# A change to a kernel

A Trainium2 kernel in raw Bass. Each change is traced through the code before it is run; then its result is given, and at the end why.

## The inputs

The reference program's inputs, by name, type and shape:

~~~text
x: float32 [4, 32, 128, 128]
L0_conv_filters: float32 [24, 2, 15, 15]
L0_conv_w1: float32 [32, 768]
L0_conv_b1: float32 [32]
L1_conv_weight: float32 [32, 32, 5, 5]
L2_conv_w1: float32 [32, 128]
L2_conv_b1: float32 [128]
L2_conv_w2: float32 [128, 288]
L2_conv_b2: float32 [288]
L3_conv_weights1: float32 [32, 32, 16, 16]
~~~

## The kernel

This version passes the check below. Parts that the changes do not touch are left out, as marked.

~~~python
import math
from contextlib import ExitStack
import numpy as np
import concourse.bass as bass
from concourse import mybir
from concourse.alu_op_type import AluOpType as ALU
F32 = mybir.dt.float32
F16 = mybir.dt.float16
ACT = mybir.ActivationFunctionType
AX = mybir.AxisListType
ABSMAX = bass.bass_isa.ReduceOp.absmax
B, C, H, W = 4, 32, 128, 128
P = 128
HR, WR = H // 2, W // 2
NPIX = HR * WR
SO = 24
KF = 15
M0 = 4 * SO
TINY = 1e-30
EPS = 1e-5
PADW = WR + 8
ROW = 2 * PADW
# ... lines 23 to 28 left out
NG = B * NQ
SLOTS = 4
# ... lines 31 to 45 stand in the diff
    with es:
        def sb(name, shape, dt=F32, stack=es):
            return stack.enter_context(nc.sbuf_tensor(name, shape, dt))
        def sem(name):
            return es.enter_context(nc.semaphore(name))
        X = sb("X", [P, B * NPIX])
        cst = sb("cst", [P, CONST_COLS])
        yscale = sb("yscale", [P, 1])
        lwh = sb("lwh", [P, K1, P], F16)
        lwl = sb("lwl", [P, K1, P], F16)
        lscale = sb("lscale", [P, 1])
        bst = sb("bst", [P, B * NCH, 6])
        mv = sb("mv", [P, B, 2])
        mom = sb("mom", [P, B, 2])
        red = sb("red", [P, B, 2])
        var = sb("var", [P, B])
        std = sb("std", [P, B])
        rstd = sb("rstd", [P, B])
        shift = sb("shift", [P, B])
# ... lines 65 to 70 left out
        wmax = sb("wmax", [P, 2])
        wall = sb("wall", [P, 2])
        wrec = sb("wrec", [P, 2])
        wload = sb("wload", [P, NPAIR * 3 * P])
# ... lines 75 to 79 left out
        fws = sb("fws", [P, 4, M0], F32, s0)
        fwh = sb("fwh", [P, 4, M0], F16, s0)
        fwl = sb("fwl", [P, 4, M0], F16, s0)
        w1h = sb("w1h", [P, NPAIR, 3, P], F16, s0)
        w1l = sb("w1l", [P, NPAIR, 3, P], F16, s0)
        w1x = sb("w1x", [P, 2, 2, P], F16, s0)
        HL = sb("HL", [P, HR, 2, PADW], F16, s0)
# ... lines 87 to 93 left out
        t32 = sb("t32", [P, NPIX], F32, s1)
        PH = sb("PH", [P, 2, 2, PR1, PC1], F16, s1)
# ... lines 96 to 105 stand in the diff
        krec = sb("krec", [P, 1], F32, s2)
        kscale = sb("kscale", [P, B], F32, s2)
        W2 = sb("W2", [P, K2 * 4, C], F32, s2)
        W2h = sb("W2h", [P, 2, K2, P], F16, s2)
        W2l = sb("W2l", [P, 2, K2, P], F16, s2)
# ... lines 111 to 116 left out
        G = sb("G", [P, 2, B * C], F32, s3)
        XX = sb("XX", [P, 2, B, 2, C], F32, s3)
        WW = sb("WW", [P, 2, C, 2, C], F32, s3)
        R = sb("R", [P, 2, B, C], F32, s3)
        LL = sb("LL", [P, 4, B, 4, C], F32, s3)
# ... lines 122 to 126 left out
        pc = es.enter_context(nc.psum_tensor("pc", [P, 4, CHUNK], F32))
        py = es.enter_context(nc.psum_tensor("py", [P, 2, CHUNK], F32))
        pn = es.enter_context(nc.psum_tensor("pn", [P, CHUNK], F32))
# ... lines 130 to 135 stand in the diff
        const_in = sem("const_in")
        xt_in = [sem(f"xt_in{b}") for b in range(B)]
        fw_in = sem("fw_in")
        w1_in = sem("w1_in")
# ... lines 140 to 145 left out
        frow_ready = sem("frow_ready")
        fcol_ready = sem("fcol_ready")
# ... lines 148 to 153 stand in the diff
        patch_in = [sem(f"patch_in{i}") for i in range(SLOTS)]
        conv_done = sem("conv_done")
# ... lines 156 to 172 left out
        x1_done = sem("x1_done")
        norm_ready = sem("norm_ready")
# ... lines 175 to 182 stand in the diff
        hid_ready = sem("hid_ready")
        k_sum = sem("k_sum")
        kmax_ready = sem("kmax_ready")
        kall_ready = sem("kall_ready")
# ... lines 187 to 201 left out
        inv_out = sem("inv_out")
# ... lines 203 to 219 stand in the diff
                    plane = 2 * pr + pcol
# ... lines 221 to 223 left out
                    sp.dma_start(planes_ap[:, plane, 0:top], flat[:, 0:top]).then_inc(zeros_out, 16)
                    sp.dma_start(planes_ap[:, plane, end:PLANE], flat[:, 0:PLANE - end]).then_inc(zeros_out, 16)
            sp.wait_ge(zeros_out, 16 * 8)
            sp.wait_ge(w1_split, 1)
            sp.dma_start(wload[:, 0:K1 * P], lw).then_inc(lw_in, 16)
            for b in range(B):
                sp.wait_ge(planes_out, (b + 1) * 64)
                with sp.Fori(0, NQ) as q:
                    with sp.Fori(0, CQ) as cq:
                        for s in range(SLOTS):
                            sp.wait_ge(conv_done, q * STEPS + cq * BODY
                                       + (b * NQ * STEPS + 3 * (s // 2 - 1) + AHEAD))
                            for plane in range(4):
# ... lines 237 to 240 left out
                                sp.dma_start(dst, src).then_inc(patch_in[s], 16)
            sp.wait_ge(y_out, 1 + NG)
            for b in range(B):
                if b >= 2:
                    sp.wait_ge(x1_done, b - 1)
                sp.dma_start(xin[:, b % 2, :], xn[:, b * NPIX:(b + 1) * NPIX]).then_inc(xn_in[b % 2], 16)
# ... lines 247 to 253 stand in the diff
            for s in range(4):
                sp.dma_start(bas[:, s, :], basis[s]).then_inc(bas_in[s], 16)
            for s in range(2):
                sp.dma_start(ibas[:, s, :, :], ibasis[s]).then_inc(ibas_in[s], 16)
            with sp.Fori(1, TT // 4) as t4:
                for s in range(4):
                    sp.wait_ge(spec_tile, 4 * t4 + (s - 3))
# ... lines 261 to 271 left out
        def _(gp):
            steps = [0]
            def link(ins):
                steps[0] += 1
                ins.then_inc(p_chain, 1)
                gp.wait_ge(p_chain, steps[0])
            nc.gpsimd.memset(HL[:, :, :, :], 0.0).then_inc(zeros_set, 1)
            nc.gpsimd.memset(zero16[:, :], 0.0)
# ... lines 280 to 287 stand in the diff
                hi = HL[:, :, 0, 4:4 + WR]
                lo = HL[:, :, 1, 4:4 + WR]
                if b == 0:
# ... lines 291 to 296 stand in the diff
                    link(nc.gpsimd.tensor_tensor(lo, xb3, hi, ALU.subtract))
                for a in range(2):
                    for e in range(2):
                        plane = 2 * (1 - a) + (1 - e)
                        at = (3 + a) * ROW - (1 - e)
                        g = 2 * a + e
# ... lines 303 to 315 stand in the diff
                n = WL[:, kt, 1, :].rearrange("p (o i) -> p o i", i=C)
                link(nc.gpsimd.tensor_tensor(WW[:, kt, :, 0, :], a, n, ALU.add))
                link(nc.gpsimd.tensor_tensor(WW[:, kt, :, 1, :], a, n, ALU.subtract))
            nc.gpsimd.tensor_scalar(WW[:, :, :, :, :].rearrange("p k o t i -> p (k o t i)"),
                                    WW[:, :, :, :, :].rearrange("p k o t i -> p (k o t i)"),
                                    0.5, None, ALU.mult).then_inc(ww_ready, 1)
            gp.wait_ge(ww_ready, 1)
            gp.wait_ge(XX_ready, 2)
            for b in range(B):
                nc.gpsimd.tensor_tensor(
                    prod[:, b, :, :], WW[:, 1, :, :, :].rearrange("p o t i -> p o (t i)"),
                    XX[:, 1, b, :, :].rearrange("p t i -> p (t i)").unsqueeze(1).broadcast_to([P, C, 2 * C]),
                    ALU.mult).then_inc(prod_ready, 1)
        @block.scalar
        def _(act):
# ... lines 331 to 337 stand in the diff
                                     ACT.Square).then_inc(square_done, 1)
                act.wait_ge(power_done, t + 1)
                nc.scalar.activation(mag[:, k % 2, :], power[:, k % 2, :], ACT.Sqrt).then_inc(mag_done, 1)
            def group_out(g):
                act.wait_ge(y_ready, g + 1)
                nc.scalar.activation(X[:, bass.ds(g * (2 * CHUNK), 2 * CHUNK)],
                                     py[:, :, :].rearrange("p h n -> p (h n)"), ACT.Identity,
                                     bias=cc("b1"), scale=yscale[:, 0:1]).then_inc(y_out, 1)
# ... lines 346 to 380 stand in the diff
                    act.wait_ge(xT_done, 2 * t2 + (s + 1 + 2))
                    nc.scalar.activation(xT[:, s, :], py[:, s, :], ACT.Identity).then_inc(xT_out, 1)
        @block.vector
        def _(ve):
            steps = [0]
            def link(ins):
                steps[0] += 1
                ins.then_inc(v_chain, 1)
                ve.wait_ge(v_chain, steps[0])
            def batch_stats(b):
                for i in range(NCH):
                    last = nc.vector.bn_stats(bst[:, i, :], X[:, b * NPIX + i * CHUNK:b * NPIX + (i + 1) * CHUNK])
                link(last)
            def aggregate(to, n):
                for i in range(n):
                    last = nc.vector.bn_aggr(to[:, i, :], bst[:, i * NCH:(i + 1) * NCH, :].rearrange("p n s -> p (n s)"))
                link(last)
            def moments_of(mv, n):
# ... lines 399 to 414 stand in the diff
                    ins.then_inc(done, 1)
# ... lines 416 to 429 stand in the diff
            for i in range(4):
                last = nc.vector.tensor_copy(frow[0:1, i * SO:(i + 1) * SO], fall[0:1, :])
            link(last)
            for j in range(2):
# ... lines 434 to 436 left out
                last = nc.vector.tensor_copy(frows[0:1, 2, 64 + j * 32:96 + j * 32], frow[0:1, 0:32])
            last.then_inc(frow_ready, 1)
            link(nc.vector.tensor_tensor(
                fws[:, :, :].rearrange("p g (x s) -> p (g x) s", s=SO),
                fws[:, :, :].rearrange("p g (x s) -> p (g x) s", s=SO),
# ... lines 442 to 448 stand in the diff
            ve.wait_ge(zeros_out, 16 * 8)
            link(nc.vector.tensor_copy(HL[:, :, 0, 4:4 + WR], xb3))
            nc.vector.tensor_tensor(HL[:, :, 1, 4:4 + WR], xb3, HL[:, :, 0, 4:4 + WR], ALU.subtract).then_inc(staged, 1)
            ve.wait_ge(fcol_ready, 1)
            link(nc.vector.tensor_copy(fcol[:, :], pw[:, 0:3]))
            ve.wait_ge(w1_in, 16)
            w1s = wload[:, :].rearrange("p (n t m) -> p n t m", n=NPAIR, t=3)
            for i in range(3):
                last = nc.vector.tensor_scalar(w1s[:, :, i, :], w1s[:, :, i, :], fcol[:, i:i + 1], None, ALU.mult)
            link(last)
            nc.vector.tensor_reduce(wmax[:, 0:1], wload[:, :], AX.X, ALU.max,
# ... lines 460 to 474 stand in the diff
                    pair = k // 3
                    ve.wait_ge(w1x_free, g * NPAIR + cq * 2 + (pair + 1))
                    for i, wt in enumerate((w1h, w1l)):
                        nc.vector.tensor_copy(w1x[:, pair, i, :],
                                              wt[:, bass.ds(cq * 2 + pair, 1), 2, :].rearrange("p o m -> p (o m)")
                                              ).then_inc(w1x_ready, 1)
                ve.wait_ge(square_done, t + 1)
                nc.vector.tensor_tensor(power[:, k % 2, :], sq[:, k % 2, 0, :], sq[:, k % 2, 1, :],
                                        ALU.add).then_inc(power_done, 1)
                ve.wait_ge(mag_done, t + 1)
                nc.vector.tensor_copy(mhl[:, k % 3, 0, :], mag[:, k % 2, :]).then_inc(mag_hi, 1)
                ve.wait_ge(mag_hi, t + 1)
                nc.vector.tensor_tensor(mhl[:, k % 3, 1, :], mag[:, k % 2, :], mhl[:, k % 3, 0, :],
                                        ALU.subtract).then_inc(maghl_done, 1)
            def group_stats(g):
                ve.wait_ge(y_out, g + 2)
                for i in range(2):
# ... lines 492 to 521 stand in the diff
                xb = X[:, b * NPIX:(b + 1) * NPIX]
                nc.vector.tensor_tensor(xb, xb, xin[:, b % 2, :], ALU.add).then_inc(x1_done, 1)
# ... lines 524 to 561 stand in the diff
                link(nc.vector.tensor_copy(rows[:, :, HR + 2, 1:1 + WR], rows[:, :, 2, 1:1 + WR]))
                nc.vector.tensor_copy(rows[:, :, :, 0], rows[:, :, :, 1])
# ... lines 564 to 566 left out
                nc.vector.tensor_copy(rows[:, :, :, WR + 2], rows[:, :, :, 2]).then_inc(padded, 1)
            def filters(k):
                b = JOBS[k][1]
                if b == 0:
                    ve.wait_ge(v_in, 32)
# ... lines 572 to 587 stand in the diff
                    W2[:, :, :], kk[:, :].unsqueeze(2).broadcast_to([P, 4 * K2, C]),
                    cc("chan").unsqueeze(1).broadcast_to([P, 4 * K2, C]), ALU.mult))
# ... lines 590 to 592 left out
                nc.vector.tensor_tensor(W2l[:, b % 2, :, :].rearrange("p s m -> p (s m)"), flat, fh,
                                        ALU.subtract).then_inc(filters_ready, 1)
# ... lines 595 to 615 stand in the diff
            finish_norm(LASTJOB, B)
            with ve.Fori(0, TT // 2) as t2:
                for s in range(2):
                    ve.wait_ge(xT_done, 2 * t2 + (s + 1))
                    for b in range(B):
                        last = nc.vector.tensor_scalar(xg[:, s, b, :], X[:, bass.ds(t2 * (2 * P) + (b * NPIX + s * P), P)],
# ... lines 622 to 665 left out
            for n in range(NCH):
                for b in range(B):
                    i = n * B + b
                    ve.wait_ge(inv_done, i + 1)
                    xc = X[:, b * NPIX + n * CHUNK:b * NPIX + (n + 1) * CHUNK]
                    nc.vector.tensor_tensor(xc, xc, pc[:, i % 4, :], ALU.add).then_inc(inv_out, 1)
# ... lines 672 to 697 stand in the diff
                slot = [(2 * pair + j) % SLOTS for j in range(2)]
# ... lines 699 to 730 left out
            def zeros(to, start, stop):
                return nc.tensor.matmul(to, zero16[:, :], zero16[:, :].unsqueeze(1).broadcast_to([P, 4, P]),
                                        start=start, stop=stop)
            def step(g, cq, s, ahead=True):
                if ahead:
                    pe.wait_ge(square_done, g * STEPS + cq * BODY + (s + 1))
                    conv(s + 2, g * CQ + cq + (s + 2) // BODY)
                mix(g, cq, s)
# ... lines 739 to 742 left out
            def close_sum():
                for h in range(2):
                    last = zeros(py[:, h, :], False, True)
# ... lines 746 to 751 stand in the diff
                    for s in range(BODY):
                        step(g, cq, s)
# ... lines 754 to 756 left out
            with pe.Fori(0, CQ - 1) as cq:
                for s in range(BODY):
                    step(g, cq, s)
# ... lines 760 to 790 stand in the diff
                    pe.wait_ge(v_in, 32)
# ... lines 792 to 810 stand in the diff
                pe.wait_ge(xg_ready, t + 1)
                for b in range(B):
                    last = nc.tensor.transpose(py[:, s % 2, b * P:(b + 1) * P], xg[:, s % 2, b, :], cc("ident"))
                last.then_inc(xT_done, 1)
# ... lines 815 to 842 left out
            for n in range(NCH):
                pe.wait_ge(ibas_in[n % 2], 16 * (n // 2 + 1))
                for b in range(B):
# ... lines 846 to 848 left out
                    for m in range(4):
                        last = nc.tensor.matmul(pc[:, i % 4, :], LL[:, m, b, :, :].rearrange("p g o -> p (g o)"),
# ... lines 851 to 858 stand in the diff
        at += n
    return where, at
CONST_AT, CONST_COLS = _const_columns()
def _shape_constants():
    p = np.arange(P)
    chan, ph = p % C, p // C
    parts = {}
# ... lines 866 to 870 left out
    m = np.arange(MODES * MODES)
    minus = (-(m // MODES)) % MODES * MODES + (-(m % MODES)) % MODES
# ... lines 873 to 884 stand in the diff
    parts["taps"] = taps.reshape(P, -1)
    k1, k2 = (m // MODES).reshape(2, P), (m % MODES).reshape(2, P)
    for name, f in (("cosw", np.cos), ("sinw", np.sin)):
        table = [[f(2 * math.pi * (k1[kt] * (g // 2) + k2[kt] * (g % 2)) / H) / H for g in range(4)] for kt in range(2)]
        parts[name] = np.array(table).transpose(2, 0, 1).reshape(P, 8)
# ... lines 890 to 914 left out
def _mix(w):
    one = np.zeros((C, 4, SO, 4, C), w.dtype)
    for g in range(4):
        one[:, g, :, g, :] = w.reshape(C, C, SO).transpose(1, 2, 0)
    rows = one.reshape(NPAIR, 2, M0, P).transpose(1, 2, 0, 3)
# ... lines 920 to 922 left out
    out[:64, :, 2] = rows[:, 64:].reshape(64, NPAIR, P)
# ... lines 924 to 938 stand in the diff
def _modes(w):
    n = np.roll(np.flip(w, (-2, -1)), (1, 1), (-2, -1))
    return [np.ascontiguousarray(v.transpose(2, 3, 1, 0)).reshape(2, P, C * C) for v in (w, n)]
def kernel(x, L0_conv_filters, L0_conv_w1, L0_conv_b1, L1_conv_weight, L2_conv_w1, L2_conv_b1, L2_conv_w2,
# ... lines 943 to 945 left out
    x = np.asarray(x)
# ... lines 947 to 953 stand in the diff
    basis, ibasis = _bases()
    w3, w3n = _modes(np.asarray(L3_conv_weights1))
    arrays = {
        "xt": _phases(x.transpose(0, 1, 3, 2)),
        "xn": _phases(x),
        "fw": _filters(np.asarray(L0_conv_filters)),
# ... lines 960 to 967 stand in the diff
        "basis": basis,
# ... lines 969 to 978 left out
~~~

## The check

Each version is built for the chip and then run in the instruction-level simulator with its race detector on. The run must end, and the outputs must be finite and agree with the reference within bounds. A version can fail by a data race, a semaphore race, a deadlock, NaN or inf, wrong values, a read of memory that it has not written, or a refusal by the build. The simulator fills memory that was never written with NaN and refuses most reads of bytes that still belong to an earlier tile.

## Change 1, to the kernel above

~~~diff
--- before.py
+++ after.py
@@ -31,15 +31,18 @@
 CQ = C // SLOTS
 CHUNK = 512
 NCH = NPIX // CHUNK
-K1 = 16
-K2 = 9
+K1 = 9
+K2 = 6
+TAPS = 9
+TILES = {1: [(i, 7) for i in range(0, 63, 7)] + [(63, 2)],
+         2: [(i, 8) for i in range(0, 64, 8)] + [(64, 1)]}
 PR1, PC1 = HR + 3, WR + 4
 MODES = 16
 NPAIR = C // 2
 STEPS = 3 * NPAIR
 BODY = 3 * SLOTS // 2
 AHEAD = BODY
-BANKS = 4
+FREE = 10
 TT = NPIX // P
 def build(nc, xt, xn, fw, w1, lw, v1, v2, w3, w3n, const, basis, ibasis, out):
     es = ExitStack()
@@ -96,10 +99,10 @@
         s1.close()
         s2 = ExitStack()
         v1s = sb("v1s", [C, P], F32, s2)
-        v2s = sb("v2s", [P, K2, P], F32, s2)
+        v2s = sb("v2s", [P, TAPS, P], F32, s2)
         hid = sb("hid", [P, 1], F32, s2)
         pool = sb("pool", [P, 2], F32, s2)
-        k9 = sb("k9", [P, K2], F32, s2)
+        k9 = sb("k9", [P, TAPS], F32, s2)
         kk = sb("kk", [P, K2 * 4], F32, s2)
         kmax = sb("kmax", [P, 1], F32, s2)
         kall = sb("kall", [P, 1], F32, s2)
@@ -130,6 +133,8 @@
         pw = es.enter_context(nc.psum_tensor("pw", [P, CHUNK], F32))
         planes = nc.dram_tensor("planes", [P, 4, PLANE], F16)
         planes_ap = planes.ap()
+        def bank(i):
+            return pc[:, i % 4, :] if i < 8 else py[:, i - 8, :]
         def cc(name):
             at, n = CONST_AT[name]
             return cst[:, at:at + n]
@@ -148,6 +153,8 @@
         fw_split = sem("fw_split")
         wmax_ready = sem("wmax_ready")
         wall_ready = sem("wall_ready")
+        wrec_ready = sem("wrec_ready")
+        w1_hi = sem("w1_hi")
         w1_split = sem("w1_split")
         lw_split = sem("lw_split")
         staged = sem("staged")
@@ -175,8 +182,10 @@
         border_clear = sem("border_clear")
         hi_done = sem("hi_done")
         padded = sem("padded")
-        chunk_done = sem("chunk_done")
-        chunk_out = sem("chunk_out")
+        tile_done = sem("tile_done")
+        tile_out = sem("tile_out")
+        lo_done = sem("lo_done")
+        lw_scale = sem("lw_scale")
         v_in = sem("v_in")
         pool_ready = sem("pool_ready")
         hid_sum = sem("hid_sum")
@@ -203,17 +212,19 @@
         saved = sem("saved")
         v_chain = sem("v_chain")
         p_chain = sem("p_chain")
-        LASTJOB = 2 + 2 * B
+        JOB1 = 3
+        LASTJOB = JOB1 + 2 * B
         JOBS = [(1, b) for b in range(B)] + [(2, b) for b in range(B)]
+        TILES_BEFORE = [sum(len(TILES[layer]) for layer, _ in JOBS[:k]) for k in range(2 * B + 1)]
         block = es.enter_context(nc.Block())
         @block.sync
         def _(sp):
+            sp.dma_start(fws[:, :, :].rearrange("p g m -> p (g m)"), fw).then_inc(fw_in, 16)
+            sp.dma_start(X[:, 0:NPIX], xt[:, 0:NPIX]).then_inc(xt_in[0], 16)
             sp.dma_start(cst[:, :], const).then_inc(const_in, 16)
-            sp.dma_start(fws[:, :, :].rearrange("p g m -> p (g m)"), fw).then_inc(fw_in, 16)
-            for b in range(B):
+            sp.dma_start(wload[:, :], w1).then_inc(w1_in, 16)
+            for b in range(1, B):
                 sp.dma_start(X[:, b * NPIX:(b + 1) * NPIX], xt[:, b * NPIX:(b + 1) * NPIX]).then_inc(xt_in[b], 16)
-                if b == 0:
-                    sp.dma_start(wload[:, :], w1).then_inc(w1_in, 16)
             sp.wait_ge(zeros_set, 1)
             for pr in range(2):
                 for pcol in range(2):
@@ -247,7 +258,7 @@
             sp.wait_ge(x1_done, B)
             sp.dma_start(v1s[:, :], v1).then_inc(v_in, 16)
             sp.dma_start(v2s[:, :, :].rearrange("p t m -> p (t m)"), v2).then_inc(v_in, 16)
-            sp.wait_ge(chunk_out, BANKS + 2 * B * NCH)
+            sp.wait_ge(tile_out, FREE + TILES_BEFORE[2 * B])
             for kt in range(2):
                 sp.dma_start(WL[:, kt, 0, :], w3[kt]).then_inc(w3_in, 16)
                 sp.dma_start(WL[:, kt, 1, :], w3n[kt]).then_inc(w3_in, 16)
@@ -280,8 +291,6 @@
             nc.gpsimd.memset(zero32[:, :], 0.0).then_inc(zeros_set, 1)
             gp.wait_ge(fmax_ready, 1)
             nc.gpsimd.partition_all_reduce(fall[:, :], fmax[:, :], P, ABSMAX).then_inc(fall_ready, 1)
-            gp.wait_ge(wmax_ready, 1)
-            nc.gpsimd.partition_all_reduce(wall[:, 0:1], wmax[:, 0:1], P, ABSMAX).then_inc(wall_ready, 1)
             for b in range(B):
                 xb = X[:, b * NPIX:(b + 1) * NPIX]
                 xb3 = xb.rearrange("p (r w) -> p r w", w=WR)
@@ -291,6 +300,7 @@
                     gp.wait_ge(staged, 1)
                     gp.wait_ge(zeros_out, 16 * 8)
                 else:
+                    gp.wait_ge(norm_ready, 1)
                     link(nc.gpsimd.tensor_scalar(xb, xb, rstd[:, b:b + 1], shift[:, b:b + 1], ALU.mult, ALU.add))
                     gp.wait_ge(planes_out, 64 * b)
                     link(nc.gpsimd.tensor_copy(hi, xb3))
@@ -303,13 +313,34 @@
                         gp.dma_start(planes_ap[b * C:(b + 1) * C, plane, at:at + IMG_RUN],
                                      HL[32 * g:32 * g + 32, :, :, :].rearrange("p r h w -> p (r h w)")
                                      ).then_inc(planes_out, 16)
-            gp.wait_ge(wmax_ready, 2)
-            nc.gpsimd.partition_all_reduce(wall[:, 1:2], wmax[:, 1:2], P, ABSMAX).then_inc(wall_ready, 1)
+                if b == 0:
+                    for i in range(2):
+                        gp.wait_ge(wmax_ready, i + 1)
+                        nc.gpsimd.partition_all_reduce(wall[:, i:i + 1], wmax[:, i:i + 1], P,
+                                                       ABSMAX).then_inc(wall_ready, 1)
+            gp.wait_ge(lw_scale, 1)
+            wl = wload[:, 0:K1 * P]
+            flat_h = lwh[:, :, :].rearrange("p s m -> p (s m)")
+            link(nc.gpsimd.tensor_scalar(wl, wl, wrec[:, 1:2], None, ALU.mult))
+            link(nc.gpsimd.tensor_copy(flat_h, wl))
+            nc.gpsimd.tensor_tensor(lwl[:, :, :].rearrange("p s m -> p (s m)"), wl, flat_h,
+                                    ALU.subtract).then_inc(lw_split, 1)
             gp.wait_ge(y_out, 1 + NG)
             nc.gpsimd.memset(PH[:, :, :, :, :].rearrange("p k h r w -> p (k h r w)"), 0.0).then_inc(border_clear, 1)
-            for b in range(B):
-                gp.wait_ge(kmax_ready, b + 1)
-                nc.gpsimd.partition_all_reduce(kall[:, :], kmax[:, :], P, ABSMAX).then_inc(kall_ready, 1)
+            def low_part(k):
+                layer, b = JOBS[k]
+                s = k % 2
+                gp.wait_ge(hi_done, 2 * (k + 1))
+                gp.wait_ge(border_clear, 1)
+                ins = nc.gpsimd.tensor_tensor(PH[:, s, 1, 1:1 + HR, 1:1 + WR],
+                                              t32[:, :].rearrange("p (r w) -> p r w", w=WR),
+                                              PH[:, s, 0, 1:1 + HR, 1:1 + WR], ALU.subtract)
+                ins.then_inc(lo_done, 1)
+            for k in range(2 * B):
+                if k >= B:
+                    gp.wait_ge(kmax_ready, k - B + 1)
+                    nc.gpsimd.partition_all_reduce(kall[:, :], kmax[:, :], P, ABSMAX).then_inc(kall_ready, 1)
+                low_part(k)
             gp.wait_ge(w3_in, 64)
             for kt in range(2):
                 a = WL[:, kt, 0, :].rearrange("p (o i) -> p o i", i=C)
@@ -331,7 +362,11 @@
             def root(j, n):
                 act.wait_ge(var_ready, j + 1)
                 nc.scalar.activation(std[:, 0:n], var[:, 0:n], ACT.Sqrt).then_inc(std_ready, 1)
-            root(0, B)
+            root(0, 1)
+            act.wait_ge(wrec_ready, 1)
+            nc.scalar.activation(w1h[:, :, :, :].rearrange("p n t m -> p (n t m)"), wload[:, :], ACT.Identity,
+                                 scale=wrec[:, 0:1]).then_inc(w1_hi, 1)
+            root(1, B - 1)
             def step(t, k, n=None):
                 act.wait_ge(conv_done, t + (1 + AHEAD))
                 nc.scalar.activation(sq[:, k % 2, :, :], pc[:, 2 * (k % 2):2 * (k % 2) + 2, :],
@@ -346,35 +381,38 @@
             act.wait_ge(const_in, 16)
             act.wait_ge(w1_split, 1)
             step(0, 0)
-            step(1, 1)
             with act.Fori(0, NG - 1) as g:
                 with act.Fori(0, CQ) as cq:
                     for s in range(BODY):
-                        step(g * STEPS + cq * BODY + (s + 2), s + 2)
+                        step(g * STEPS + cq * BODY + (s + 1), s + 1)
                 group_out(g)
             g = NG - 1
             with act.Fori(0, CQ - 1) as cq:
                 for s in range(BODY):
-                    step(cq * BODY + (g * STEPS + s + 2), s + 2)
-            for s in range(BODY - 2):
-                step(g * STEPS + (CQ - 1) * BODY + s + 2, s + 2)
+                    step(cq * BODY + (g * STEPS + s + 1), s + 1)
+            for s in range(BODY - 1):
+                step(g * STEPS + (CQ - 1) * BODY + s + 1, s + 1)
             group_out(g)
-            root(1, B)
-            act.wait_ge(norm_ready, 1)
+            root(2, B)
+            act.wait_ge(norm_ready, 2)
             for b in range(B):
                 xb = X[:, b * NPIX:(b + 1) * NPIX]
                 nc.scalar.activation(xb, xb, ACT.Identity, bias=shift[:, b:b + 1],
                                      scale=rstd[:, b:b + 1]).then_inc(in_done, 1)
             for k, (layer, b) in enumerate(JOBS):
-                root(2 + k, 1)
-                act.wait_ge(norm_ready, 2 + k)
+                root(JOB1 + k, 1)
+                act.wait_ge(norm_ready, 3 + k)
                 if k < 2:
                     act.wait_ge(border_clear, 1)
                 else:
-                    act.wait_ge(chunk_done, NCH * (k - 1))
-                nc.scalar.activation(PH[:, k % 2, 0, 1:1 + HR, 1:1 + WR],
-                                     X[:, b * NPIX:(b + 1) * NPIX].rearrange("p (r w) -> p r w", w=WR),
+                    act.wait_ge(tile_done, TILES_BEFORE[k - 1])
+                if k >= 1:
+                    act.wait_ge(lo_done, k)
+                xb = X[:, b * NPIX:(b + 1) * NPIX]
+                nc.scalar.activation(PH[:, k % 2, 0, 1:1 + HR, 1:1 + WR], xb.rearrange("p (r w) -> p r w", w=WR),
                                      ACT.Identity, bias=shift[:, 0:1], scale=rstd[:, 0:1]).then_inc(hi_done, 1)
+                nc.scalar.activation(t32[:, :], xb, ACT.Identity, bias=shift[:, 0:1],
+                                     scale=rstd[:, 0:1]).then_inc(hi_done, 1)
             root(LASTJOB, B)
             with act.Fori(0, TT // 2) as t2:
                 for s in range(2):
@@ -399,16 +437,16 @@
                 nc.vector.tensor_copy(mom[:, 0:n, 0], mv[:, 0:n, 0])
                 link(nc.vector.tensor_tensor(mom[:, 0:n, 1], mv[:, 0:n, 0], mv[:, 0:n, 0], ALU.mult))
                 nc.vector.tensor_tensor(mom[:, 0:n, 1], mom[:, 0:n, 1], mv[:, 0:n, 1], ALU.add).then_inc(moments, 1)
-            def finish_norm(j, n, done=None):
+            def finish_norm(j, n, done=None, first=0):
+                r, sh = rstd[:, first:first + n], shift[:, first:first + n]
                 ve.wait_ge(group_sums, j + 1)
                 link(nc.vector.tensor_copy(red[:, 0:n, :].rearrange("p n s -> p (n s)"), pn[:, 0:2 * n]))
                 link(nc.vector.tensor_tensor(var[:, 0:n], red[:, 0:n, 0], red[:, 0:n, 0], ALU.mult))
                 link(nc.vector.tensor_tensor(var[:, 0:n], red[:, 0:n, 1], var[:, 0:n], ALU.subtract))
                 nc.vector.tensor_scalar(var[:, 0:n], var[:, 0:n], 0.0, EPS, ALU.max, ALU.add).then_inc(var_ready, 1)
                 ve.wait_ge(std_ready, j + 1)
-                link(nc.vector.reciprocal(rstd[:, 0:n], std[:, 0:n]))
-                ins = nc.vector.scalar_tensor_tensor(shift[:, 0:n], red[:, 0:n, 0], -1.0, rstd[:, 0:n],
-                                                     ALU.mult, ALU.mult)
+                link(nc.vector.reciprocal(r, std[:, 0:n]))
+                ins = nc.vector.scalar_tensor_tensor(sh, red[:, 0:n, 0], -1.0, r, ALU.mult, ALU.mult)
                 if done is None:
                     link(ins)
                 else:
@@ -416,14 +454,10 @@
             ve.wait_ge(fw_in, 16)
             nc.vector.tensor_reduce(fmax[:, :], fws[:, :, :].rearrange("p g (x s) -> p s (g x)", s=SO),
                                     AX.X, ALU.max, apply_absolute_value=True).then_inc(fmax_ready, 1)
-            for b in range(B):
-                ve.wait_ge(xt_in[b], 16)
-                for i in range(NCH):
-                    last = nc.vector.bn_stats(bst[:, b * NCH + i, :],
-                                              X[:, b * NPIX + i * CHUNK:b * NPIX + (i + 1) * CHUNK])
-            link(last)
-            aggregate(mv, B)
-            moments_of(mv, B)
+            ve.wait_ge(xt_in[0], 16)
+            batch_stats(0)
+            aggregate(mv, 1)
+            moments_of(mv, 1)
             ve.wait_ge(fall_ready, 1)
             link(nc.vector.tensor_scalar(fall[:, :], fall[:, :], TINY, None, ALU.max))
             link(nc.vector.reciprocal(frec[:, :], fall[:, :]))
@@ -442,7 +476,7 @@
                 frec[:, :].unsqueeze(1).broadcast_to([P, 16, SO]), ALU.mult))
             link(nc.vector.tensor_copy(fwh[:, :, :], fws[:, :, :]))
             nc.vector.tensor_tensor(fwl[:, :, :], fws[:, :, :], fwh[:, :, :], ALU.subtract).then_inc(fw_split, 1)
-            finish_norm(0, B)
+            finish_norm(0, 1)
             xb = X[:, 0:NPIX]
             xb3 = xb.rearrange("p (r w) -> p r w", w=WR)
             link(nc.vector.tensor_scalar(xb, xb, rstd[:, 0:1], shift[:, 0:1], ALU.mult, ALU.add))
@@ -460,15 +494,27 @@
                                     apply_absolute_value=True).then_inc(wmax_ready, 1)
             ve.wait_ge(wall_ready, 1)
             link(nc.vector.tensor_scalar(yscale[:, :], wall[:, 0:1], TINY, None, ALU.max))
-            link(nc.vector.reciprocal(wrec[:, 0:1], yscale[:, :]))
-            link(nc.vector.tensor_scalar(wload[:, :], wload[:, :], wrec[:, 0:1], None, ALU.mult))
-            flat_h = w1h[:, :, :, :].rearrange("p n t m -> p (n t m)")
-            link(nc.vector.tensor_copy(flat_h, wload[:, :]))
-            nc.vector.tensor_tensor(w1l[:, :, :, :].rearrange("p n t m -> p (n t m)"), wload[:, :], flat_h,
-                                    ALU.subtract).then_inc(w1_split, 1)
+            nc.vector.reciprocal(wrec[:, 0:1], yscale[:, :]).then_inc(wrec_ready, 1)
+            for b in range(1, B):
+                ve.wait_ge(xt_in[b], 16)
+                for i in range(NCH):
+                    last = nc.vector.bn_stats(bst[:, (b - 1) * NCH + i, :],
+                                              X[:, b * NPIX + i * CHUNK:b * NPIX + (i + 1) * CHUNK])
+                if b == 1:
+                    ve.wait_ge(w1_hi, 1)
+                    nc.vector.scalar_tensor_tensor(w1l[:, :, :, :].rearrange("p n t m -> p (n t m)"), wload[:, :],
+                                                   wrec[:, 0:1], w1h[:, :, :, :].rearrange("p n t m -> p (n t m)"),
+                                                   ALU.mult, ALU.subtract).then_inc(w1_split, 1)
+            link(last)
+            aggregate(mv, B - 1)
+            moments_of(mv, B - 1)
+            finish_norm(1, B - 1, norm_ready, first=1)
             ve.wait_ge(lw_in, 16)
-            wl = wload[:, 0:K1 * P]
-            nc.vector.tensor_reduce(wmax[:, 1:2], wl, AX.X, ALU.max, apply_absolute_value=True).then_inc(wmax_ready, 1)
+            nc.vector.tensor_reduce(wmax[:, 1:2], wload[:, 0:K1 * P], AX.X, ALU.max,
+                                    apply_absolute_value=True).then_inc(wmax_ready, 1)
+            ve.wait_ge(wall_ready, 2)
+            link(nc.vector.tensor_scalar(lscale[:, :], wall[:, 1:2], TINY, None, ALU.max))
+            nc.vector.reciprocal(wrec[:, 1:2], lscale[:, :]).then_inc(lw_scale, 1)
             def step(g, cq, k):
                 t = g * STEPS + cq * BODY + k
                 if k % 3 == 2:
@@ -492,30 +538,22 @@
                     nc.vector.bn_stats(bst[:, bass.ds(g * 2 + i, 1), :].rearrange("p o s -> p (o s)"),
                                        X[:, bass.ds(g * (2 * CHUNK) + i * CHUNK, CHUNK)]).then_inc(group_stat, 1)
             step(0, 0, 0)
-            step(0, 0, 1)
             with ve.Fori(0, NG - 1) as g:
                 with ve.Fori(0, CQ) as cq:
                     for s in range(BODY):
-                        step(g, cq, s + 2)
+                        step(g, cq, s + 1)
                 group_stats(g)
             g = NG - 1
             with ve.Fori(0, CQ - 1) as cq:
                 for s in range(BODY):
-                    step(g, cq, s + 2)
-            for s in range(BODY - 2):
-                step(g, CQ - 1, s + 2)
+                    step(g, cq, s + 1)
+            for s in range(BODY - 1):
+                step(g, CQ - 1, s + 1)
             group_stats(g)
             ve.wait_ge(group_stat, 2 * NG)
-            ve.wait_ge(wall_ready, 2)
-            link(nc.vector.tensor_scalar(lscale[:, :], wall[:, 1:2], TINY, None, ALU.max))
-            link(nc.vector.reciprocal(wrec[:, 1:2], lscale[:, :]))
-            link(nc.vector.tensor_scalar(wl, wl, wrec[:, 1:2], None, ALU.mult))
-            link(nc.vector.tensor_copy(lwh[:, :, :].rearrange("p s m -> p (s m)"), wl))
-            nc.vector.tensor_tensor(lwl[:, :, :].rearrange("p s m -> p (s m)"), wl,
-                                    lwh[:, :, :].rearrange("p s m -> p (s m)"), ALU.subtract).then_inc(lw_split, 1)
             aggregate(mv, B)
             moments_of(mv, B)
-            finish_norm(1, B, norm_ready)
+            finish_norm(2, B, norm_ready)
             for b in range(B):
                 ve.wait_ge(xn_in[b % 2], 16 * (b // 2 + 1))
                 ve.wait_ge(in_done, b + 1)
@@ -524,38 +562,33 @@
             ve.wait_ge(x1_done, B)
             def prepare(k):
                 layer, b = JOBS[k]
-                s = k % 2
                 if layer == 2:
-                    ve.wait_ge(chunk_out, BANKS + NCH * (b + 1))
+                    ve.wait_ge(tile_out, FREE + TILES_BEFORE[b + 1])
                 batch_stats(b)
                 aggregate(mv, 1)
                 moments_of(mv, 1)
-                finish_norm(2 + k, 1, norm_ready)
-                ve.wait_ge(norm_ready, 2 + k)
+                if k >= 1:
+                    ve.wait_ge(hi_done, 2 * k)
+                finish_norm(JOB1 + k, 1, norm_ready)
                 if layer == 2:
+                    ve.wait_ge(norm_ready, 3 + k)
                     nc.vector.tensor_scalar(pool[:, 0:1], pn[:, 2:3], rstd[:, 0:1], shift[:, 0:1],
                                             ALU.mult, ALU.add).then_inc(pool_ready, 1)
                     filters(k)
-                if k < 2:
-                    ve.wait_ge(border_clear, 1)
-                else:
-                    ve.wait_ge(chunk_done, NCH * (k - 1))
-                    if k in (B, B + 1):
-                        for r0, r1 in ((0, 1), (1 + HR, PR1)):
-                            link(nc.vector.memset(PH[:, s, :, r0:r1, :], 0.0))
-                        for c0, c1 in ((0, 1), (1 + WR, PC1)):
-                            link(nc.vector.memset(PH[:, s, :, :, c0:c1], 0.0))
-                xb = X[:, b * NPIX:(b + 1) * NPIX]
-                link(nc.vector.tensor_scalar(t32[:, :], xb, rstd[:, 0:1], shift[:, 0:1], ALU.mult, ALU.add))
-                ve.wait_ge(hi_done, k + 1)
-                hi = PH[:, s, 0, 1:1 + HR, 1:1 + WR]
-                lo = PH[:, s, 1, 1:1 + HR, 1:1 + WR]
-                ins = nc.vector.tensor_tensor(lo, t32[:, :].rearrange("p (r w) -> p r w", w=WR), hi, ALU.subtract)
+            def border(k):
+                layer, b = JOBS[k]
+                s = k % 2
+                rows = PH[:, s, :, :, :]
+                ve.wait_ge(lo_done, k + 1)
                 if layer == 2:
-                    ins.then_inc(padded, 1)
+                    if k >= B + 2:
+                        nc.vector.memset(rows[:, :, 0, 0:1], 0.0).then_inc(padded, 1)
+                        return
+                    for r0, r1 in ((0, 1), (1 + HR, PR1)):
+                        link(nc.vector.memset(rows[:, :, r0:r1, :], 0.0))
+                    link(nc.vector.memset(rows[:, :, :, 0:1], 0.0))
+                    nc.vector.memset(rows[:, :, :, 1 + WR:PC1], 0.0).then_inc(padded, 1)
                     return
-                link(ins)
-                rows = PH[:, s, :, :, :]
                 nc.vector.tensor_copy(rows[:, :, 0, 1:1 + WR], rows[:, :, 1, 1:1 + WR])
                 nc.vector.tensor_copy(rows[0:64, :, HR + 1, 1:1 + WR], rows[0:64, :, HR, 1:1 + WR])
                 nc.vector.tensor_copy(rows[64:128, :, HR + 1, 1:1 + WR], rows[64:128, :, HR - 1, 1:1 + WR])
@@ -572,16 +605,16 @@
                 ve.wait_ge(hid_sum, b + 1)
                 nc.vector.tensor_scalar(hid[:, :], pw[:, 8:9], cc("vb1"), 0.0, ALU.add, ALU.max).then_inc(hid_ready, 1)
                 ve.wait_ge(k_sum, b + 1)
-                link(nc.vector.tensor_tensor(k9[:, :], pw[:, 16:16 + K2], cc("vb2"), ALU.add))
+                link(nc.vector.tensor_tensor(k9[:, :], pw[:, 16:16 + TAPS], cc("vb2"), ALU.add))
                 nc.vector.tensor_reduce(kmax[:, :], k9[:, :], AX.X, ALU.max,
                                         apply_absolute_value=True).then_inc(kmax_ready, 1)
                 ve.wait_ge(kall_ready, b + 1)
                 link(nc.vector.tensor_scalar(kscale[:, b:b + 1], kall[:, :], TINY, None, ALU.max))
                 link(nc.vector.reciprocal(krec[:, :], kscale[:, b:b + 1]))
                 link(nc.vector.tensor_scalar(k9[:, :], k9[:, :], krec[:, 0:1], None, ALU.mult))
-                masks = cc("taps").rearrange("p (t n) -> p t n", t=K2)
+                masks = cc("taps").rearrange("p (t n) -> p t n", t=TAPS)
                 link(nc.vector.tensor_scalar(kk[:, :], masks[:, 0, :], k9[:, 0:1], None, ALU.mult))
-                for t in range(1, K2):
+                for t in range(1, TAPS):
                     link(nc.vector.scalar_tensor_tensor(kk[:, :], masks[:, t, :], k9[:, t:t + 1], kk[:, :],
                                                         ALU.mult, ALU.add))
                 link(nc.vector.tensor_tensor(
@@ -595,21 +628,36 @@
             def evict(k):
                 layer, b = JOBS[k]
                 scale = lscale[:, 0:1] if layer == 1 else kscale[:, b:b + 1]
-                for n in range(NCH):
-                    ve.wait_ge(chunk_done, NCH * k + n + 1)
-                    xc = X[:, b * NPIX + n * CHUNK:b * NPIX + (n + 1) * CHUNK]
-                    nc.vector.scalar_tensor_tensor(xc, pc[:, n % 4, :], scale, xc, ALU.mult,
-                                                   ALU.add).then_inc(chunk_out, 1)
+                xb = X[:, b * NPIX:(b + 1) * NPIX].rearrange("p (r w) -> p r w", w=WR)
+                for i, (w0, n) in enumerate(TILES[layer]):
+                    ve.wait_ge(tile_done, TILES_BEFORE[k] + i + 1)
+                    parts = [(32 * g, 32, g // 2, g % 2) for g in range(4)] if layer == 1 else \
+                        [(64 * a, 64, a, 0) for a in range(2)]
+                    cols = WR + 1 if layer == 1 else WR
+                    acc = bank(i)[:, 0:n * cols].rearrange("p (r w) -> p r w", w=cols)
+                    todo = []
+                    for at, size, a, e in parts:
+                        lo, hi = max(w0 - a, 0), min(w0 + n - a, HR)
+                        if lo < hi:
+                            todo.append((slice(at, at + size), lo, hi, lo + a - w0, e))
+                    for ps, lo, hi, r, e in todo:
+                        last = nc.vector.scalar_tensor_tensor(xb[ps, lo:hi, :], acc[ps, r:r + hi - lo, e:e + WR],
+                                                              scale[ps], xb[ps, lo:hi, :], ALU.mult, ALU.add)
+                    last.then_inc(tile_out, 1)
             prepare(0)
+            border(0)
             prepare(1)
+            border(1)
             evict(0)
             for k in range(2, 2 * B + 1):
                 if k < 2 * B:
                     prepare(k)
                 evict(k - 1)
+                if k < 2 * B:
+                    border(k)
                 if k > B:
                     b = k - 1 - B
-                    ve.wait_ge(chunk_out, BANKS + NCH * k)
+                    ve.wait_ge(tile_out, FREE + TILES_BEFORE[k])
                     batch_stats(b)
                     link(nc.vector.bn_aggr(mv3[:, b, :], bst[:, 0:NCH, :].rearrange("p n s -> p (n s)")))
             moments_of(mv3, B)
@@ -672,26 +720,25 @@
         @block.tensor
         def _(pe):
             nc.tensor.sem_inc(conv_done, AHEAD)
-            nc.tensor.sem_inc(chunk_out, BANKS)
+            nc.tensor.sem_inc(tile_out, FREE)
             nc.tensor.sem_inc(w1x_free, 2)
             nc.tensor.sem_inc(y_out, 1)
             nc.tensor.sem_inc(xT_done, 2)
             def stats(j, n, pooled=False):
                 pe.wait_ge(moments, j + 1)
-                ins = nc.tensor.matmul(pn[:, 0:2 * n], cc("channel" if j == 1 else "group"),
+                ins = nc.tensor.matmul(pn[:, 0:2 * n], cc("channel" if j == 2 else "group"),
                                        mom[:, 0:n, :].rearrange("p n s -> p (n s)"), start=True, stop=True)
                 if pooled:
                     ins = nc.tensor.matmul(pn[:, 2:4], cc("channel"), mom[:, 0:1, :].rearrange("p n s -> p (n s)"),
                                            start=True, stop=True)
                 ins.then_inc(group_sums, 1)
             pe.wait_ge(const_in, 16)
-            stats(0, B)
+            stats(0, 1)
             pe.wait_ge(frow_ready, 1)
             for i in range(3):
                 last = nc.tensor.matmul(pw[:, i:i + 1], frows[0:1, i, :], cc("one")[0:1, :], start=True, stop=True)
             last.then_inc(fcol_ready, 1)
             pe.wait_ge(fw_split, 1)
-            pe.wait_ge(w1_split, 1)
             pe.wait_ge(zeros_set, 2)
             def conv(k, quad):
                 pair, kind = k // 3, k % 3
@@ -746,6 +793,8 @@
                 last.then_inc(y_ready, 1)
             conv(0, 0)
             conv(1, 0)
+            pe.wait_ge(w1_split, 1)
+            stats(1, B - 1)
             with pe.Fori(0, NG - 1) as g:
                 open_sum(g)
                 with pe.Fori(0, CQ) as cq:
@@ -760,31 +809,42 @@
             for s in range(BODY):
                 step(g, CQ - 1, s, ahead=s < BODY - 2)
             close_sum()
-            stats(1, B)
+            stats(2, B)
             pe.wait_ge(lw_split, 1)
+            def window_sum(k, to, row, rows, done=True):
+                layer, b = JOBS[k]
+                nx, cols = (3, WR + 1) if layer == 1 else (3, WR)
+                total, mm = 3 * (K1 if layer == 1 else K2), 0
+                for s in range(total // 3):
+                    sy, sx = s // nx, s % nx
+                    if layer == 1:
+                        hi, lo = lwh[:, s, :], lwl[:, s, :]
+                    else:
+                        hi, lo = W2h[:, b % 2, s, :], W2l[:, b % 2, s, :]
+                    for wt, h in ((hi, 0), (hi, 1), (lo, 0)):
+                        last = nc.tensor.matmul(to, wt, PH[:, k % 2, h, bass.ds(row + sy, rows), sx:sx + cols],
+                                                start=(mm == 0), stop=(mm == total - 1))
+                        mm += 1
+                last.then_inc(tile_done, 1)
             def block_conv(k, half):
                 layer, b = JOBS[k]
-                side = 4 if layer == 1 else 3
                 if half == 0:
                     pe.wait_ge(padded, k + 1)
                     if layer == 2:
                         pe.wait_ge(filters_ready, b + 1)
-                with pe.Fori(0, BANKS) as i:
-                    pe.wait_ge(chunk_out, i + (NCH * k + BANKS * half + 1))
-                    mm, total = 0, 3 * side * side
-                    for s in range(side * side):
-                        sy, sx = s // side - 1, s % side - 1
-                        if layer == 1:
-                            hi, lo = lwh[:, s, :], lwl[:, s, :]
-                        else:
-                            hi, lo = W2h[:, b % 2, s, :], W2l[:, b % 2, s, :]
-                        for wt, h in ((hi, 0), (hi, 1), (lo, 0)):
-                            last = nc.tensor.matmul(
-                                pc[:, bass.ds(i, 1), :].rearrange("p o n -> p (o n)"), wt,
-                                PH[:, k % 2, h, bass.ds(i * 8 + (half * 32 + 1 + sy), 8), 1 + sx:1 + sx + WR],
-                                start=(mm == 0), stop=(mm == total - 1))
-                            mm += 1
-                    last.then_inc(chunk_done, 1)
+                rows, cols = (7, WR + 1) if layer == 1 else (8, WR)
+                before = TILES_BEFORE[k]
+                freed = FREE + ((TILES_BEFORE[k - 1] + 4 if k else -6) if half == 0 else before) + 1
+                with pe.Fori(0, 4) as i:
+                    pe.wait_ge(tile_out, i + freed)
+                    window_sum(k, pc[:, bass.ds(i, 1), 0:rows * cols].rearrange("p o n -> p (o n)"),
+                               i * rows + half * 4 * rows, rows)
+                if half == 1:
+                    for i in range(8, len(TILES[layer])):
+                        row, n = TILES[layer][i]
+                        if k:
+                            pe.wait_ge(tile_out, FREE + before)
+                        window_sum(k, bank(i)[:, 0:n * cols], row, n)
             def filter_net(k):
                 b = JOBS[k][1]
                 if b == 0:
@@ -792,19 +852,19 @@
                 pe.wait_ge(pool_ready, b + 1)
                 nc.tensor.matmul(pw[:, 8:9], v1s[:, :], pool[0:C, 0:1], start=True, stop=True).then_inc(hid_sum, 1)
                 pe.wait_ge(hid_ready, b + 1)
-                for t in range(K2):
+                for t in range(TAPS):
                     last = nc.tensor.matmul(pw[:, 16 + t:17 + t], v2s[:, t, :], hid[:, :], start=True, stop=True)
                 last.then_inc(k_sum, 1)
-            stats(2, 1)
+            stats(JOB1, 1)
             for k in range(2 * B):
                 block_conv(k, 0)
                 if k + 1 < 2 * B:
-                    stats(3 + k, 1, pooled=k + 1 >= B)
+                    stats(JOB1 + 1 + k, 1, pooled=k + 1 >= B)
                     if k + 1 >= B:
                         filter_net(k + 1)
                 block_conv(k, 1)
             stats(LASTJOB, B)
-            pe.wait_ge(chunk_out, BANKS + 2 * B * NCH)
+            pe.wait_ge(tile_out, FREE + TILES_BEFORE[2 * B])
             for m in range(4):
                 zeros(pc[:, m, :], True, False)
             def transposes(t, s):
@@ -851,8 +911,8 @@
                                                 ibas[:, n % 2, m, :], start=(m == 0), stop=(m == 3))
                     last.then_inc(inv_done, 1)
 def _const_columns():
-    widths = [("group", P), ("channel", P), ("ident", P), ("mirror", 4 * P), ("taps", K2 * 4 * K2), ("chan", C),
-              ("cosw", 8), ("sinw", 8), ("one", 1), ("b1", 1), ("vb1", 1), ("vb2", K2)]
+    widths = [("group", P), ("channel", P), ("ident", P), ("mirror", 4 * P), ("taps", TAPS * 4 * K2), ("chan", C),
+              ("cosw", 8), ("sinw", 8), ("one", 1), ("b1", 1), ("vb1", 1), ("vb2", TAPS)]
     at, where = 0, {}
     for name, n in widths:
         where[name] = (at, n)
@@ -873,12 +933,12 @@
     full = np.zeros((2 * P, 2 * P))
     full[minus, m] = 1.0
     parts["mirror"] = full.reshape(2, P, 2, P).transpose(1, 0, 2, 3).reshape(P, 4 * P)
-    taps = np.zeros((P, K2, K2, 2, 2))
+    taps = np.zeros((P, TAPS, K2, 2, 2))
     for q in range(4):
         for s in range(K2):
             for a in range(2):
                 for e in range(2):
-                    dy = 2 * (s // 3 - 1) + q // 2 - a + 1
+                    dy = 2 * (s // 3) + q // 2 - (2 - a) + 1
                     dx = 2 * (s % 3 - 1) + q % 2 - e + 1
                     if 0 <= dy < 3 and 0 <= dx < 3:
                         taps[ph == q, 3 * dy + dx, s, a, e] = 1.0
@@ -924,15 +984,15 @@
     out[64:, :, 2] = rows[:, :32].reshape(64, NPAIR, P)
     return out.reshape(P, NPAIR * 3 * P)
 def _blocks(w):
-    out = np.zeros((2, 2, C, 4, 4, 2, 2, C), w.dtype)
+    out = np.zeros((2, 2, C, 3, 3, 2, 2, C), w.dtype)
     for a in range(2):
         for e in range(2):
-            for sy in range(4):
-                for sx in range(4):
+            for sy in range(3):
+                for sx in range(3):
                     for oa in range(2):
                         for oe in range(2):
-                            i = 3 - (2 * (sy - 1) + a - oa)
-                            j = 3 - (2 * (sx - 1) + e - oe)
+                            i = 3 - (2 * sy + a - (2 - oa))
+                            j = 3 - (2 * sx + e - (2 - oe))
                             if 0 <= i < 5 and 0 <= j < 5:
                                 out[a, e, :, sy, sx, oa, oe, :] = w[:, :, i, j].T
     return out.reshape(P, K1 * P)
@@ -947,7 +1007,7 @@
     parts = _shape_constants()
     parts["b1"] = np.tile(np.asarray(L0_conv_b1), 4)[:, None]
     parts["vb1"] = np.asarray(L2_conv_b1)[:, None]
-    parts["vb2"] = np.tile(np.asarray(L2_conv_b2).reshape(C, K2), (4, 1))
+    parts["vb2"] = np.tile(np.asarray(L2_conv_b2).reshape(C, TAPS), (4, 1))
     const = np.zeros((P, CONST_COLS), np.float32)
     for name, (at, n) in CONST_AT.items():
         const[:, at:at + n] = parts[name]
@@ -960,8 +1020,8 @@
         "w1": _mix(np.asarray(L0_conv_w1)),
         "lw": _blocks(np.asarray(L1_conv_weight)),
         "v1": np.ascontiguousarray(L2_conv_w1),
-        "v2": np.ascontiguousarray(np.tile(np.asarray(L2_conv_w2).reshape(P, C, K2).transpose(0, 2, 1),
-                                           (1, 1, 4))).reshape(P, K2 * P),
+        "v2": np.ascontiguousarray(np.tile(np.asarray(L2_conv_w2).reshape(P, C, TAPS).transpose(0, 2, 1),
+                                           (1, 1, 4))).reshape(P, TAPS * P),
         "w3": w3,
         "w3n": w3n,
         "const": const,
~~~

### Trace

1. Hunks in order.
 - K1 16→9, K2 9→6, TAPS=9; TILES has 10 windows for layer 1 and 9 for layer 2; FREE=10.
 - v2s and k9 use TAPS; `bank(i)` maps 0..7 to pc i%4 and 8, 9 to py.
 - New semaphores: wrec_ready, w1_hi, tile_done, tile_out, lo_done, lw_scale.
 - sp: load order, tile_out wait.
 - gp: wmax reductions moved, norm_ready wait, lwh/lwl split, `low_part`.
 - act: w1h, lead of one step, roots renumbered, t32 written.
 - vector: batch 0 statistics alone, w1l, batches 1..3 later, step lead 1, `border`, new `evict`.
 - PE: stats(1) after two convs, `window_sum`, `block_conv`.
 - Host: taps, `_blocks`, TAPS shapes.

2. Startup cycle: does anyone wait on itself? PE does stats(0), frow matmuls, then conv(0), conv(1), needing patches. sp issues patches only after w1_split and planes_out 64. w1_split on vector needs wall_ready 1, xt_in[1] and w1_hi. gp gives wall_ready 1 after batch 0's plane DMAs, which need only staged and zeros_out. w1_hi on act follows root(0,1) and wrec_ready. So w1_split comes, the patches arrive (sp's first wait is 3, and conv_done starts at 6), and PE reaches stats(1, B-1) with moments 2 given. Vector's finish_norm(1) gets group_sums 2 and std_ready 2, and raises norm_ready to 1. wmax_ready 2 follows lw_in, and gp waits for it before batch 1. Nothing in vector's path to it needs gp's batch 1. No cycle.

3. wload: act reads it for w1h, vector reads it for w1l after `ve.wait_ge(w1_hi, 1)`, and sp overwrites it only after w1_split. The unscaled wload times wrec in both places gives the same pair as before. gp rescales columns 0:1152 after lw_scale, which follows wall_ready 2 and lw_in; vector no longer touches them. gp's three instructions are linked. PE waits for lw_split. Closed.

4. Do rstd and shift for batches 1..3 exist before gp reads them? `finish_norm(1, B - 1, norm_ready, first=1)` writes columns 1..3; gp waits for norm_ready 1 before batch 1. Column 0 stays. pn, mom and std are reused after group_sums 1 and linked reads.

5. Step lead. Vector runs k=0, then 1..6 per body. k%3==2 falls at k=2 and 5, pair 0 and 1, as at lead 2 (k=2..7). Tail k=1..5 ends at t=47 of the last group. Act has the same numbers. At group end act has done t up to 48g+48, needing conv(48g+48), which PE issues at its step 48g+46, before close_sum. So y_ready can arrive. Slots k%2 and k%3 agree with t since BODY=6. Closed.

6. Norm counts: roots 0, 1, 2, then 3+k, and 11 last. norm_ready is 1, 2, 3+k, and act waits for 2 and 3+k. Only stats j==2 uses "channel", correct for the instance norm after layer 0. Shared rstd[:,0] is rewritten in prepare(k) only after hi_done 2k, meaning both act instructions of job k-1 are complete.

7. PH and t32. Act's job k waits for tile_done TILES_BEFORE[k-1] (PE is done with job k-2, same slot) and lo_done k (gp has read t32). gp waits for hi_done 2(k+1) and writes lo. border waits for lo_done k+1, and padded follows. PE waits for padded k+1, so act, gp and vector writes are all ordered before its reads. t32 now has act as its writer; its first write is behind norm_ready 3, later than every user of earlier memory.

8. Borders for layer 2: slots 0 and 1 are zeroed at k=4 and 5 on rows 0, 65..66 and columns 0, 65..67, now after the interior. The interior is rows 1..64, columns 1..64, so nothing useful is erased. For k=6, 7 the zeros remain and one element each of hi and lo is rewritten to signal padded.

9. Bank credits. Job 0 half 0 waits for 5..8, and 10 are given. Half 1 waits for 11..14: eviction of tiles 0..3, whose banks tiles 4..7 reuse. Tiles 8, 9 go to py, free since the last y_out. Job 1 half 0 waits for 10+0+5+i: job 0's tile 4+i evicted, exactly bank i's last user. Job 1 half 1 waits for 10+10+1+i; its py tiles wait for 20. Job 5: before=49, half 0 waits for 10+40+5+i, correct for the nine tiles of job 4. No engine reads a bank × quadrant while PE writes it, which the Trainium skill's PSUM page makes the condition. The unlinked evict parts touch disjoint rows and partitions; the last increments.

10. Deadlock in the job pipeline? Vector: prepare(1) needs stats(4), which PE issues between the halves of job 0. evict(0) needs half 1, whose credits evict(0) itself yields tile by tile: tile 4 needs only tile 0 evicted. prepare(2) needs stats after job 1 half 0, whose credits come from evict(0), already done. border(2) comes after evict(1) and PE needs it only for job 2. gp at k=4 waits for kmax_ready from filters(4), after low_part(3), which needs only act job 3. No cycle.

11. Geometry. Layer 1: 7*65=455 columns, in one bank. Window w, tap sy reads PH row w+sy, at most 64+2=66<67; columns at most 2+64=66<68. Input minus output row is 2sy-2+a+oa, as `3 - (2 * sy + a - (2 - oa))`; diffs -1..3 are covered by sy 0..2 for oa 0 and 1. Layer 2: 8*64=512; dy-1=2sy-2+q//2+a, and sy 0..1 covers -1..1 for both a. Columns keep three taps.

12. evict slices. Tile (0,7), a=1: lo=0, hi=6, r=1, rows 1..6 of the tile. Middle tile (28,7), a=1: 27..33, r=0. Tile (63,2): a=0 takes row 63, a=1 takes 62..63. Layer 2's (64,1): a=0 skipped, a=1 row 63. Every output row once. Operands start at partitions 0/32/64/96, equal across X, PSUM and scale. PSUM is only one tensor input, which the Trainium skill's PSUM page allows. Each read element was written by the matmul.

13. `pc[:, bass.ds(i, 1), 0:rows * cols]` merges a size-1 dimension with a different stride; `wt[:, bass.ds(...), 2, :]` already merges such a one. Tap mask width 9*4*6 equals its column entry; 18 matmuls for layer 2 and 27 for layer 1 match start/stop. W2 tensors shrink. The s1/s2 overlay details are in left-out lines, and the s2 footprint only falls.

14. Final users: w3 loading, zeros on pc and transposes into py wait for tile_out 10+76, the last eviction. The riskiest access is reuse of PSUM banks by windows, closed by `pe.wait_ge(tile_out, i + freed)` and the py wait. No fault was found; the forecast is a pass.

Verdict before the run: it passes the check (chance of passing: 84 in 100).

### Result

The version passed the check.

## Why change 1 passed

A near version deadlocked:

~~~text
DeadlockException: Deadlock detected!
simulate(): machine quiescent with 19 timeline(s) still parked — deadlock:
  core 0 I-1093: parked on SemWait { wait: SyncWait { sync_type: semaphore, id: 140, ant_name: Some("group_sums"), wait_mode: sem_ge_imm, wait_value: Some(2), wait_reg: None }, receive_overhead_ns: 7 }
  core 0 I-2472: parked on SemWait { wait: SyncWait { sync_type: semaphore, id: 123, ant_name: Some("patch_in0"), wait_mode: sem_ge_imm, wait_value: Some(64), wait_reg: None }, receive_overhead_ns: 12 }
[cut]
~~~

From that version to this one:

~~~diff
--- before.py
+++ after.py
@@ -292,7 +292,4 @@
             gp.wait_ge(fmax_ready, 1)
             nc.gpsimd.partition_all_reduce(fall[:, :], fmax[:, :], P, ABSMAX).then_inc(fall_ready, 1)
-            for i in range(2):
-                gp.wait_ge(wmax_ready, i + 1)
-                nc.gpsimd.partition_all_reduce(wall[:, i:i + 1], wmax[:, i:i + 1], P, ABSMAX).then_inc(wall_ready, 1)
             for b in range(B):
                 xb = X[:, b * NPIX:(b + 1) * NPIX]
@@ -317,4 +314,9 @@
                                      HL[32 * g:32 * g + 32, :, :, :].rearrange("p r h w -> p (r h w)")
                                      ).then_inc(planes_out, 16)
+                if b == 0:
+                    for i in range(2):
+                        gp.wait_ge(wmax_ready, i + 1)
+                        nc.gpsimd.partition_all_reduce(wall[:, i:i + 1], wmax[:, i:i + 1], P,
+                                                       ABSMAX).then_inc(wall_ready, 1)
             gp.wait_ge(lw_scale, 1)
             wl = wload[:, 0:K1 * P]
~~~

The easiest place to break is startup. Vector raises `wmax_ready` to 2 only after `finish_norm(1, B - 1, norm_ready, first=1)`, which waits for `group_sums` 2. PE gives that in `stats(1, B - 1)`, behind `conv(0, 0)` and `conv(1, 0)`, which need patches. The patch loop on sync first waits for `planes_out` 64, and those 64 come from gp's batch 0 stores.

In the near version gp ran both reductions before the batch loop, so it had to pass `gp.wait_ge(wmax_ready, i + 1)` with i = 1 before storing a plane. That closes a ring: vector on `group_sums`, PE on patches, sync on `planes_out`, gp on `wmax_ready`. The message prints two of its waits, `group_sums` at 2 and `patch_in0` at 64; the gp and sync waits are likely among the cut ones.

Placing the reductions under `if b == 0:` after batch 0's `dma_start` calls cuts the ring. The first reduction's result is still delivered in time, since batch 0 needs only `staged` and `zeros_out`, and vector signals `staged` before it waits for `wall_ready` 1. The deciding rule, that an engine passes its own waits in program order, comes from the code and the message.

The trace in hindsight. The forecast was right. Step 2 decided it: it walks `w1_split`, the patches, `stats(1, B-1)` and `wmax_ready` 2, and notes that gp waits for that value "before batch 1", so after batch 0's stores. Its last step, however, named PSUM bank reuse as the riskiest access rather than this order.

Step 9 is false in "touch disjoint rows and partitions": for tile (0,7) the a=0 parts write rows 0..6 and the a=1 parts rows 0..5, so only the partitions are disjoint. Its conclusion stands.

Step 6 is too wide in "Only stats j==2 uses "channel"": the `pooled` branch of `stats` also multiplies by `cc("channel")` for the layer 2 jobs. Only the first matmul of `stats` is limited to j == 2, and the change leaves the pooled one as it was.

Step 13 rested on left-out lines for the overlay. The pass settles that doubt and the merged `pc` view for the build and simulator; a chip run is not run.

To carry over. When one engine's program delays work behind a matmul that needs DMA data, follow each reduction another engine waits for back to its producer, and check that no wait whose producer comes behind that matmul stands before the stores that feed that matmul.
